# A change to a kernel

A Trainium2 kernel in raw Bass. Each change is traced through the code before it is run; then its result is given, and at the end why.

## The inputs

From the reference program:

~~~python
kernel_name = 'mk_gnn_resnorm_d4_gnn_r16_e42ae9'
~~~

The reference program's inputs, by name, type and shape:

~~~text
x: float32 [6250, 128]
src: int32 [100000]
dst: int32 [100000]
edge_attr_4: float32 [100000, 4]
edge_attr_8: float32 [100000, 8]
node_vec1: float32 [6250, 1]
L0_gnn_w_lin1_s: float32 [32, 32]
L0_gnn_w_lin1_v: float32 [32, 32]
L0_gnn_fc_w1: float32 [8, 64]
L0_gnn_fc_w2: float32 [64, 128]
L0_gnn_w_lin2_s: float32 [64, 32]
L0_gnn_w_lin2_v: float32 [64, 32]
L1_gnn_W0: float32 [128, 256]
L1_gnn_b0: float32 [256]
L1_gnn_W1: float32 [256, 256]
L1_gnn_b1: float32 [256]
L1_gnn_W2: float32 [256, 256]
L1_gnn_b2: float32 [256]
L1_gnn_W3: float32 [256, 128]
L1_gnn_b3: float32 [128]
L1_gnn_a0: float32 [1]
L1_gnn_a1: float32 [1]
L1_gnn_a2: float32 [1]
L1_gnn_g0: float32 [256]
L1_gnn_beta0: float32 [256]
L1_gnn_g1: float32 [256]
L1_gnn_beta1: float32 [256]
L1_gnn_g2: float32 [256]
L1_gnn_beta2: float32 [256]
L2_gnn_W_self: float32 [128, 128]
L2_gnn_b_self: float32 [128]
L2_gnn_W_neigh: float32 [128, 128]
L2_gnn_b_neigh: float32 [128]
L3_gnn_W_src: float32 [128, 128]
L3_gnn_W_dst: float32 [128, 128]
L3_gnn_att_src: float32 [2, 64]
L3_gnn_att_dst: float32 [2, 64]
L3_gnn_bias: float32 [128]
L3_gnn_prelu_w: float32 [128]
~~~

## The kernel

This version passes the check below. Parts that the changes do not touch are left out, as marked.

~~~python
import numpy as np
import concourse.bass as bass
from concourse import mybir
from contextlib import ExitStack
F32 = mybir.dt.float32
I32 = mybir.dt.int32
F16 = mybir.dt.float16
U32 = mybir.dt.uint32
ALU = mybir.AluOpType
ACT = mybir.ActivationFunctionType
AX = mybir.AxisListType
P = 128
N = 6250
E = 100000
D = 128
# ... lines 16 to 18 left out
NB = NT + 1
# ... lines 20 to 26 left out
NCH = NG * G8
AG = 104
ACH = AG * G8
# ... lines 30 to 43 left out
LAST_KEY = float(1 << 23)
SPLIT_BITS = 13
SPLIT = float(1 << SPLIT_BITS)
# ... lines 47 to 53 left out
assert LEFT * P + P <= SPLIT
NSEG = NB // SEGT
HEADS, CH = 2, 64
# ... lines 57 to 60 left out
class Steps:
# ... lines 62 to 78 left out
    def wait(self, but=0):
        self.eng.wait_ge(self.c.sem, self.reached() - but)
class Chip:
    def __init__(self, nc, ctx):
        self.nc, self.ctx = nc, ctx
        sb = self.sb
        self.ps = ctx.enter_context(nc.psum_tensor("ps", [P, 8, 512], F32))
# ... lines 86 to 89 left out
        self.iota_b = sb("iota_b", [P, NB])
# ... lines 91 to 97 left out
        wide = {"dst": ACH, "src": NCH}
        self.idx = {k: sb(f"index_{k}", [P, wide[k]], I32) for k in ("dst", "src")}
        self.lo = {k: sb(f"place_{k}", [P, wide[k]]) for k in ("dst", "src")}
        self.bin_of = {k: sb(f"bin_of_{k}", [1, wide[k]], I32) for k in ("dst", "src")}
        self.order = {k: sb(f"order_{k}", [1, NB], I32) for k in ("dst", "src")}
        self.begin = {k: sb(f"left_begin_{k}", [1, NB], I32) for k in ("dst", "src")}
        self.valid = {k: sb(f"left_valid_{k}", [P, NT]) for k in ("dst", "src")}
        self.left_lo = {k: sb(f"left_place_{k}", [P, NT, 1 + (k == "dst")]) for k in ("dst", "src")}
        self.left = {k: sb(f"left_columns_{k}", [P, 1]) for k in ("dst", "src")}
        self.outside = sb("outside", [P, LEFT_GROUPS * G8])
        self.rows = sb("rows", [P, 2, G8, GW])
        self.hot = sb("hot", [P, 2, G8, P])
        self.pay = sb("pay", [P, 2, G8, PW])
        self.iota_c = self.hot[0:64, 0, :, :].rearrange("p j n -> p (j n)")[:, 0:NCH]
# ... lines 112 to 114 left out
        self.dve = sem("dve_step")
# ... lines 116 to 138 left out
def setup(c, A, s):
    nc = c.nc
    with nc.Block() as block:
        @block.gpsimd
        def _(pool):
# ... lines 144 to 148 left out
            pool.affine_select(out=c.ident[:, :], in_=c.ident[:, :], compare_op=ALU.not_equal, fill=1.0,
                               base=0, pattern=[[-1, P]], channel_multiplier=1)
            pool.affine_select(out=c.upper[:, :], in_=c.upper[:, :], compare_op=ALU.is_ge, fill=1.0,
                               base=0, pattern=[[-1, P]], channel_multiplier=1)
            pool.iota(c.iota[:, :], pattern=[[1, P]], base=0, channel_multiplier=0,
                      allow_small_or_imprecise_dtypes=True)
            pool.iota(c.iota_b[:, :], pattern=[[1, NB]], base=0, channel_multiplier=0,
                      allow_small_or_imprecise_dtypes=True)
            pool.iota(c.iota_c[:, :], pattern=[[1, NCH]], base=0, channel_multiplier=0,
                      allow_small_or_imprecise_dtypes=True)
            pool.iota(c.own[:, :], pattern=[[0, 1]], base=0, channel_multiplier=1,
# ... lines 160 to 162 left out
        def _(dve):
            st = Steps(dve, c.dve)
            st(dve.memset(s.key["dst"][:, :], PADKEY))
            st(dve.memset(s.key["src"][:, :], PADKEY))
# ... lines 167 to 171 left out
            st(dve.memset(s.pos["src"][:, :], 0.0))
# ... lines 173 to 177 left out
            st(dve.tensor_scalar(s.tie[:, :], c.iota_b[:, :], float(NT), LAST_KEY, ALU.is_ge, ALU.mult))
            st(dve.tensor_scalar(s.tie_col, c.own[:, :], float(NT), LAST_KEY, ALU.is_ge, ALU.mult)).wait()
            st(dve.tensor_tensor(s.tie[:, :], s.tie[:, :], c.iota_b[:, :], ALU.add))
            st(dve.tensor_tensor(s.tie_col, s.tie_col, c.own[:, :], ALU.add))
            st(dve.tensor_copy(c.pay[:, :, :, SRC], c.own[:, 0:1].unsqueeze(2).broadcast_to([P, 2, G8])))
        @block.sync
        def _(sp):
            sp.wait_ge(c.dve.sem, 2)
            for k in ("dst", "src"):
# ... lines 187 to 191 left out
def sort_dve(c, s, dve, k, banks):
    key, binf, lof, pos = s.key[k], s.binf, s.lof[k], s.pos[k]
# ... lines 194 to 197 left out
    value, ones, total = in_banks(banks[2]), c.ps[:, banks[1], 0:1], in_banks(banks[1])
    st = Steps(dve, c.dve)
    st(dve.tensor_scalar(s.ki[:, :], key[:, :], 7, None, ALU.arith_shift_right))
    st(dve.tensor_scalar(s.kl[:, :], key[:, :], P - 1, None, ALU.bitwise_and)).wait()
    st(dve.tensor_copy(binf[:, :], s.ki[:, :]))
    st(dve.tensor_copy(lof, s.kl[:, :])).wait()
    st(dve.tensor_scalar(s.kl[:, :], s.ki[:, :], 1, None, ALU.bitwise_and))
    st(dve.tensor_scalar(s.kh[:, :], s.ki[:, :], 1, None, ALU.arith_shift_right)).wait()
    st(dve.tensor_copy(s.odd, s.kl[:, :]))
    st(dve.tensor_copy(s.pair, s.kh[:, :])).wait()
    st(dve.tensor_scalar(value, split(s.odd), 1023.0, 1.0, ALU.mult, ALU.add))
    st(dve.memset(ones, 1.0)).wait()
    def masked(b):
        st(dve.scalar_tensor_tensor(split(masks[b % 3]), split(s.pair), float(b), value, ALU.is_equal, ALU.mult))
    def taken(b, but=0):
        c.hold(dve, c.dve, st.reached() - but)
        st(dve.copy_predicated(pos[:, :], masks[b % 3].bitcast(U32), runs[b % 2]))
        st(dve.tensor_copy(s.nch[:, b:b + 1], runs[b % 2][:, TC - 1:TC]))
    masked(0)
    for b in range(NB // 2):
        st.wait()
        st(dve.tensor_tensor_scan(runs[b % 2], ones.broadcast_to([P, TC]), masks[b % 3], 0.0, ALU.mult, ALU.add))
        if b + 1 < NB // 2:
            masked(b + 1)
        if b:
            taken(b - 1, 2 if b + 1 < NB // 2 else 1)
    taken(NB // 2 - 1)
    st.wait()
    st(dve.tensor_copy(s.ci[:, 0:NB // 2], s.nch[:, 0:NB // 2])).wait()
    st(dve.tensor_scalar(s.cj[:, 0:NB:2], s.ci[:, 0:NB // 2], 1023, None, ALU.bitwise_and))
    st(dve.tensor_scalar(s.cj[:, 1:NB:2], s.ci[:, 0:NB // 2], 10, None, ALU.arith_shift_right)).wait()
    st(dve.tensor_copy(s.cnt[:, :], s.cj[:, :])).wait()
    dve.sem_inc(s.counted.sem, 1)
    st(dve.tensor_copy(s.ki[:, :], pos[:, :])).wait()
    st(dve.tensor_scalar(s.kl[:, :], s.ki[:, :], 1023, None, ALU.bitwise_and))
    st(dve.tensor_scalar(s.kh[:, :], s.ki[:, :], 10, None, ALU.arith_shift_right)).wait()
    st(dve.tensor_copy(s.run[:, :], s.kl[:, :]))
    st(dve.tensor_copy(s.mask[:, :], s.kh[:, :])).wait()
    st(dve.tensor_tensor(s.mask[:, :], s.mask[:, :], s.run[:, :], ALU.subtract)).wait()
    st(dve.tensor_tensor(s.mask[:, :], s.mask[:, :], s.odd, ALU.mult)).wait()
    st(dve.tensor_tensor(pos[:, :], s.run[:, :], s.mask[:, :], ALU.add)).wait()
    sums = c.ps[:, banks[0], :]
    cols, full, ones_ = s.cols[k], s.nch, c.ones[0:NB, :]
    count, exc_f, exc_r, rank, f, r, start, end = s.col_i, *(cols[0:NB, i:i + 1] for i in range(7))
    dve.wait_ge(s.summed.sem, s.summed.n + 1)
    st(dve.tensor_copy(s.ci[:, :], sums[:, 0:NB]))
    st(dve.tensor_copy(count[:, 0:1], sums[0:NB, 2 * NB:2 * NB + 1]))
    st(dve.scalar_tensor_tensor(s.size_key[:, :], sums[:, 0:NB], 64.0, s.tie[:, :], ALU.mult, ALU.add))
    st(dve.scalar_tensor_tensor(s.key_col, sums[0:NB, 2 * NB:2 * NB + 1], 64.0, s.tie_col[0:NB, :], ALU.mult,
                                ALU.add)).wait()
    st(dve.tensor_scalar(s.below, s.size_key[0:NB, :], s.key_col, None, ALU.is_gt))
    st(dve.tensor_scalar(s.cj[:, :], s.ci[:, :], 7, None, ALU.arith_shift_right))
    st(dve.tensor_scalar(count[:, 1:2], count[:, 0:1], 7, None, ALU.arith_shift_right))
    st(dve.tensor_scalar(count[:, 2:3], count[:, 0:1], P - 1, None, ALU.bitwise_and)).wait()
    st(dve.tensor_copy(cols[0:NB, 3:5], count[:, 1:3])).wait()
    st(dve.tensor_scalar(s.full_of, ones_, f, None, ALU.mult))
# ... lines 254 to 281 stand in the diff
    st(dve.scalar_tensor_tensor(past, low, -1.0, s.pos[k][:, t:t + n], ALU.add, ALU.add))
    st(dve.tensor_scalar(parts_i[:, 0, :], both_i, SPLIT_BITS, None, ALU.arith_shift_right))
    st(dve.tensor_scalar(parts_i[:, 1, :], both_i, int(SPLIT) - 1, None, ALU.bitwise_and)).wait()
    st(dve.tensor_copy(parts, parts_i)).wait()
    st(dve.scalar_tensor_tensor(step, parts[:, 0, :], float(P), parts[:, 1, :], ALU.mult, ALU.subtract))
    st(dve.tensor_tensor(place, past, parts[:, 1, :], ALU.add)).wait()
    st(dve.scalar_tensor_tensor(step, past, 0.0, step, ALU.is_lt, ALU.mult)).wait()
    if k == "dst":
        dve.tensor_tensor(s.pos_i[:, t:t + n], place, step, ALU.add).then_inc(s.located.sem, 1)
    else:
        st(dve.tensor_tensor(s.pos[k][:, t:t + n], place, step, ALU.add))
def ranked(c, s, dve, k, turn, banks):
    cols = s.cols[k]
    exc_f, exc_r, rank, f, r, start, end = (cols[0:NB, i:i + 1] for i in range(7))
    st = Steps(dve, c.dve)
    st(dve.tensor_copy(cols[0:NB, 0:3], c.ps[0:NB, banks[1], 2 * NB + 1:2 * NB + 4])).wait()
    st(dve.tensor_tensor(start, exc_f, c.left[k][0:NB, :], ALU.add))
    st(dve.tensor_scalar(s.of_rank, c.iota_b[0:NB, :], rank, None, ALU.is_equal)).wait()
    st(dve.tensor_tensor(end, start, f, ALU.add))
    st(dve.tensor_scalar(s.past[0:NB, :], c.iota_c[0:NB, :], start, None, ALU.is_ge)).wait()
    st(dve.scalar_tensor_tensor(s.past[0:NT, :], c.iota_c[0:NT, :], end[0:NT, :], s.past[0:NT, :], ALU.is_lt,
                                ALU.mult)).wait()
    dve.sem_inc(s.passed.sem, 1)
    listed = c.ps[:, banks[2], :]
    dve.wait_ge(s.binned.sem, s.binned.n + turn + 1)
    st(dve.tensor_copy(c.order[k][0:1, :], listed[0:1, 0:NB]))
    st(dve.tensor_copy(c.begin[k][0:1, :], listed[0:1, NB:2 * NB]))
    st(dve.tensor_scalar(c.valid[k][:, :], listed[:, 2 * NB:2 * NB + NT], c.own[:, 0:1], None, ALU.is_gt))
    for i, bank in enumerate((banks[3], banks[0])):
        st(dve.tensor_copy(c.bin_of[k][0:1, i * (NCH // 2):(i + 1) * (NCH // 2)], c.ps[0:1, bank, 0:NCH // 2]))
    if k == "dst":
        st(dve.tensor_scalar(c.outside[:, :], c.iota[:, 0:LEFT_GROUPS * G8], c.left[k][:, 0:1], OUTSIDE, ALU.is_lt,
                             ALU.mult))
def sort_pe(c, s, pe, k, banks):
    pe.wait_ge(s.counted.sem, s.counted.n + 1)
    sums, ranks = c.ps[:, banks[0], :], c.ps[:, banks[1], :]
    pe.matmul(sums[:, 0:NB], c.ones[:, :], s.cnt[:, :], start=True, stop=True)
    pe.matmul(sums[:, NB:2 * NB], c.upper[:, :], s.cnt[:, :], start=True, stop=True)
    pe.matmul(sums[0:NB, 2 * NB:2 * NB + 1], s.cnt[:, :], c.ones[:, 0:1], start=True, stop=True).then_inc(s.summed.sem, 1)
    pe.wait_ge(s.ended.sem, s.ended.n + 1)
    pe.matmul(ranks[:, 0:NB], s.full_of, s.below, start=True, stop=True)
    pe.matmul(ranks[:, NB:2 * NB], s.rest_of, s.below, start=True, stop=True)
    pe.matmul(ranks[:, 2 * NB:2 * NB + 1], s.rest_of, c.ones[0:NB, 0:1], start=True, stop=True)
    pe.matmul(ranks[0:NB, 2 * NB + 1:2 * NB + 2], s.below, s.cols[k][0:NB, 3:4], start=True, stop=True)
    pe.matmul(ranks[0:NB, 2 * NB + 2:2 * NB + 3], s.below, s.cols[k][0:NB, 4:5], start=True, stop=True)
    pe.matmul(ranks[0:NB, 2 * NB + 3:2 * NB + 4], s.below, c.ones[0:NB, 0:1], start=True, stop=True).then_inc(s.turned.sem, 1)
def ranked_pe(c, s, pe, k, turn, banks):
    pe.wait_ge(s.passed.sem, s.passed.n + turn + 1)
    listed = c.ps[:, banks[2], :]
    pe.matmul(listed[0:1, 0:NB], c.own[0:NB, 0:1], s.of_rank, start=True, stop=True)
    pe.matmul(listed[0:1, NB:2 * NB], s.cols[k][0:NB, 1:2], s.of_rank, start=True, stop=True)
    pe.matmul(listed[:, 2 * NB:3 * NB], s.rest_of, s.of_rank, start=True, stop=True)
    half = NCH // 2
    for i, bank in enumerate((banks[3], banks[0])):
        last = pe.matmul(c.ps[0:1, bank, 0:half], c.own[0:NB, 0:1], s.past[0:NB, i * half:(i + 1) * half],
                         start=True, stop=True)
    last.then_inc(s.binned.sem, 1)
# ... lines 339 to 344 left out
def fields(c, s, dve, index, place, of_index, of_place):
    st = Steps(dve, c.dve)
    st(dve.tensor_copy(s.run[:, :], s.key[index][:, :])).wait()
    st(dve.scalar_tensor_tensor(of_index, s.run[:, :], float(PADKEY), s.run[:, :], ALU.is_lt, ALU.mult))
    st(dve.tensor_copy(of_place, s.lof[place])).wait()
def sort_dst(c, A, s, table):
# ... lines 351 to 355 left out
    with nc.Block() as block:
        @block.vector
        def _(dve):
            sort_dve(c, s, dve, "dst", (4, 5, 6, 7))
            fields(c, s, dve, "src", "dst", s.ends[:, :, 0], s.ends[:, :, 1])
# ... lines 361 to 380 left out
        def _(sp):
            sp.dma_start(c.x[:, 0:NT - 1, :], tiles(A["x"][0:(NT - 1) * P, :], NT - 1, D)).then_inc(s.x_loaded.sem, 16)
            sp.dma_start(c.x[0:LASTN, NT - 1, :], A["x"][(NT - 1) * P:N, :]).then_inc(s.x_loaded.sem, 16)
            for dst, src in s.first_weights:
                sp.dma_start(dst, src).then_inc(s.x_loaded.sem, 16)
            sp.dma_start(s.attr[:, 0:TC - 1, :], A["ea4_main"]).then_inc(s.attr_loaded.sem, 16)
            sp.dma_start(s.attr[0:TAIL, TC - 1, :], A["ea4_tail"]).then_inc(s.attr_loaded.sem, 16)
            for dst, src in s.weights:
                sp.dma_start(dst, src).then_inc(c.load.sem, 16)
# ... lines 390 to 429 left out
    return len(range(r, total, per))
def after(i, h, by=1, per=2, total=NG):
    q = i * per + h + by
    return (q // per, q % per) if q < total else None
def first(i):
    return isinstance(i, int) and i == 0
def at(q, per, start, n):
    if isinstance(q, int):
        return slice(q * per + start, q * per + start + n)
    return bass.ds(q * per + start, n)
def scatter_dst(c, A, s):
    nc = c.nc
    m = s.m
    turns = SCG + 1
    size = lambda q: G8 if q < SCG else REST
    used_by = lambda r, before: len(range(r, before, RING))
    spare = c.rows[:, :, :, :].rearrange("p h j w -> p (h j w)")[:, 0:2 * G8 * PW].rearrange(
        "p (h j w) -> p h j w", h=2, j=G8)
    slot = lambda q: c.pay[:, q % RING, :, :] if q % RING < 2 else spare[:, q % RING - 2, :, :]
    hid = s.prod[0:64, :, :].rearrange("p j a -> p (j a)")[:, 0:2048].rearrange("p (h b n) -> p h b n", h=2, b=2)
    width = lambda q, b: min(512, size(q) * P - 512 * b)
    with nc.Block() as block:
        @block.sync
        def _(sp):
            for q in range(turns):
                if q >= 2:
                    sp.wait_ge(m.h_mm.sem, m.h_mm.n + 2 * (q - 1))
                sp.dma_start(s.ea8[:, q % 2, 0:size(q) * P if q < SCG else E - SCG * G8 * P],
                             A["ea8"][:, q * G8 * P:min((q + 1) * G8 * P, E)]).then_inc(m.ea[q % 2].sem, 16)
        @block.tensor
        def _(pe):
            def hidden(q):
                pe.wait_ge(m.ea[q % 2].sem, m.ea[q % 2].n + 16 * (q // 2 + 1))
                for b in range(2):
                    if q:
                        pe.wait_ge(m.silu.sem, m.silu.n + 2 * q + b - 1)
                    pe.matmul(c.ps[0:64, b, 0:width(q, b)], s.fc1[:, :], s.ea8[:, q % 2, 512 * b:512 * b + width(q, b)],
                              start=True, stop=True).then_inc(m.h_mm.sem, 1)
            def weights(q):
                for b in range(2):
                    pe.wait_ge(m.silu.sem, m.silu.n + 2 * q + b + 1)
                    if q:
                        pe.wait_ge(m.copied.sem, m.copied.n + 2 * q + b - 1)
                    for j in range(min(4, size(q) - 4 * b)):
                        last = pe.matmul(c.ps[:, 2 + b, j * P:(j + 1) * P], hid[:, q % 2, b, j * P:(j + 1) * P],
                                         s.fc2[:, :], start=True, stop=True)
                    last.then_inc(m.w_mm.sem, 1)
            hidden(0)
            for q in range(turns):
                if q + 1 < turns:
                    hidden(q + 1)
                weights(q)
                if q == RING:
                    ranked_pe(c, s, pe, "dst", 0, (4, 5, 6, 7))
                if q == SCG // 2:
                    sort_pe(c, s, pe, "src", (4, 5, 6, 7))
                    ranked_pe(c, s, pe, "src", 1, (4, 5, 6, 7))
# ... lines 487 to 499 stand in the diff
            st(dve.scalar_tensor_tensor(s.run[:, :], s.run[:, :], float(PADKEY), s.run[:, :], ALU.is_lt, ALU.mult)).wait()
            st(dve.scalar_tensor_tensor(s.vsrc, s.run[:, :], 256.0, s.lof["src"], ALU.mult, ALU.add)).wait()
            st(dve.tensor_scalar(s.vsrc, s.vsrc, 1.0, None, ALU.add)).wait()
            for part in s.clear_early:
                st(dve.memset(part, 0.0))
        @block.scalar
        def _(act):
            def silu(q):
                for b in range(2):
                    act.wait_ge(m.h_mm.sem, m.h_mm.n + 2 * q + b + 1)
                    if q >= 2:
                        act.wait_ge(m.w_mm.sem, m.w_mm.n + 2 * (q - 2) + b + 1)
                    nc.scalar.activation(hid[:, q % 2, b, 0:width(q, b)], c.ps[0:64, b, 0:width(q, b)],
                                         ACT.Silu).then_inc(m.silu.sem, 1)
            def payload(q):
                n, pay = size(q), slot(q)
                if q >= RING:
                    act.wait_ge(m.sc[q % RING].sem, m.sc[q % RING].n + 16 * G8 * used_by(q % RING, q))
                nc.scalar.activation(pay[:, 0:n, EV:EV + 3], s.attr[:, q * G8:q * G8 + n, 1:4], ACT.Copy)
                nc.scalar.activation(pay[:, 0:n, SRC:SRC + 2], s.ends[:, q * G8:q * G8 + n, :], ACT.Copy)
                for b in range(2):
                    k = min(4, n - 4 * b)
                    act.wait_ge(m.w_mm.sem, m.w_mm.n + 2 * q + b + 1)
                    w4 = c.ps[:, 2 + b, :].rearrange("p (j a t u) -> p j a t u", j=4, a=2, t=2)
                    to = pay[:, 4 * b:4 * b + k, 0:P].rearrange("p j (a t u) -> p j a t u", a=2, t=2)
                    nc.scalar.activation(to[:, :, :, 1, :], w4[:, 0:k, :, 1, :], ACT.Copy)
                    for j in range(k):
                        last = nc.scalar.activation(to[:, j, :, 0, :], w4[:, j, :, 0, :], ACT.Copy,
                                                    scale=s.attr[:, q * G8 + 4 * b + j, 0:1])
                    last.then_inc(m.copied.sem, 1)
            act.wait_ge(s.prefilled.sem, s.prefilled.n)
            act.wait_ge(s.attr_loaded.sem, s.attr_loaded.n)
            silu(0)
            for q in range(turns):
                if q + 1 < turns:
                    silu(q + 1)
                payload(q)
        @block.gpsimd
        def _(pool):
            pool.wait_ge(s.prefilled.sem, s.prefilled.n)
            for q in range(turns):
                if q * G8 in CUT:
                    c.hold(pool, s.located, s.located.n + CUT.index(q * G8) + 1)
                c.hold(pool, m.copied, m.copied.n + 2 * q + 2)
                for j in range(size(q)):
                    t = q * G8 + j
                    pool.indirect_dma_start(s.dst_rows, bass.IndirectOffsetOnAxis(ap=s.pos_i[:, t:t + 1], axis=0),
                                            slot(q)[:, j, :], None).then_inc(m.sc[q % RING].sem, 16)
            for r in range(RING):
                pool.wait_ge(m.sc[r].sem, m.sc[r].n + 16 * sum(size(q) for q in range(r, turns, RING)))
    for x in (m.h_mm, m.silu, m.w_mm, m.copied):
        x.n += 2 * turns
    for h in range(2):
        m.ea[h].n += 16 * len(range(h, turns, 2))
    end_sort(s)
    end_ranked(s)
# ... lines 556 to 558 left out
def keep_src(c, s):
    nc = c.nc
    with nc.Block() as block:
        @block.vector
        def _(dve):
            st = Steps(dve, c.dve)
            st(dve.tensor_copy(s.kept_place, s.pos["src"]))
# ... lines 566 to 572 left out
    st = Steps(dve, c.dve)
# ... lines 574 to 585 left out
def hide_src(c, s, dve):
    st = Steps(dve, c.dve)
    st(dve.tensor_scalar(c.outside[:, :], c.iota[:, 0:LEFT_GROUPS * G8], c.left["src"][:, 0:1], OUTSIDE, ALU.is_lt,
                         ALU.mult)).wait()
    hide(c, st, "src")
def join_src(c, s, dve):
    v, st = c.nc.vector, Steps(dve, c.dve)
    spare = s.sum_i.bitcast(F32)
    st(v.tensor_scalar(s.size_key[:, 0:1], c.own[:, :], 256.0, None, ALU.mult)).wait()
    st(v.tensor_scalar(spare, s.sums[:, :], 0.0, s.size_key[:, 0:1], ALU.is_equal, ALU.mult)).wait()
    st(v.tensor_tensor(s.sums[:, :], s.sums[:, :], spare, ALU.add)).wait()
    st(v.tensor_copy(s.sum_i, s.sums[:, :])).wait()
    st(v.tensor_scalar(c.idx["src"][:, :], s.sum_i, 8, None, ALU.arith_shift_right))
    st(v.tensor_scalar(s.sum_i, s.sum_i, 255, None, ALU.bitwise_and)).wait()
    v.tensor_scalar(c.lo["src"][:, :], s.sum_i, -1.0, None, ALU.add).then_inc(s.joined.sem, 1)
# ... lines 601 to 616 left out
def lay_places(c, act, bank=PLACES):
# ... lines 618 to 620 left out
def one_hot(c, h, places):
    c.nc.vector.tensor_tensor(c.hot[:, h, :, :], c.ps[:, PLACES, 0:P].unsqueeze(1).broadcast_to([P, G8, P]),
                              places.broadcast_to([P, G8, P]), ALU.is_equal).then_inc(c.hot_ready.sem, 1)
# ... lines 624 to 651 left out
class Begin:
    def __init__(self, c, k, eng):
        self.c, self.k, self.eng, self.vals = c, k, eng, {}
    def __call__(self, k, n=7):
        if k % n == 0:
            _, self.vals[k // n] = self.c.nc.values_load_multi_w_load_instructions(
                self.c.begin[self.k][0:1, k:k + n], engines=[self.eng], min_val=0, max_val=NT * (P - 1),
                skip_runtime_bounds_check_because="the sort makes them from the counts of the bins")
# ... lines 660 to 684 left out
def messages(c, s, table, layer):
# ... lines 686 to 693 left out
    bank = lambda q, j: item(q * G8 + j) % ahead
# ... lines 695 to 697 left out
    with nc.Block() as block:
# ... lines 699 to 767 left out
        def _(pool):
# ... lines 769 to 776 left out
            pool.iota(s.wide, pattern=[[1, NCH]], base=0, channel_multiplier=0, allow_small_or_imprecise_dtypes=True)
            pool.iota(s.narrow, pattern=[[1, P]], base=0, channel_multiplier=0, allow_small_or_imprecise_dtypes=True)
        @block.vector
        def _(dve):
            def hot(i, r):
# ... lines 782 to 786 left out
                if q < LEFT_GROUPS:
                    places = s.hidden[:, q % 2, :].unsqueeze(2)
                    nc.vector.tensor_tensor(places, s.pay4[:, r, :, LO:LO + 1],
                                            c.outside[:, q * G8:(q + 1) * G8].unsqueeze(2), ALU.add).then_inc(m.masked.sem, 1)
                    dve.wait_ge(m.masked.sem, m.masked.n + q + 1)
                one_hot(c, r % 2, places)
            def products(i, r, b, step):
# ... lines 794 to 813 left out
                elif step == 2:
                    nc.vector.tensor_tensor(s.prod4[:, js, 1:4, 0:MUL], scaled_in(b, 0, 0),
                                            g[:, :, 0:1, :].broadcast_to([P, 4, 3, MUL]), ALU.mult)
                elif step == 3:
                    nc.vector.tensor_tensor(s.prod4[:, js, 1:4, MUL:2 * MUL],
                                            w[:, 1, :, :].unsqueeze(2).broadcast_to([P, 4, 3, MUL]), g[:, :, 1:4, :], ALU.mult)
# ... lines 820 to 830 left out
            def reduce(i, r):
                q = RING * i + r
                bins = load_bins(c, mybir.EngineType.DVE, "dst", q)
                products(i, r, 1, 0)
                for j in range(4):
                    layer.dve(dve, q * G8 + j)
                    add(q, j, bins[j])
                    products(i, r, 1, j + 1)
                if after(i, r, 1, RING):
                    hot(*after(i, r, 1, RING))
                    products(*after(i, r, 1, RING), 0, 0)
                for j in range(4, G8):
                    layer.dve(dve, q * G8 + j)
                    add(q, j, bins[j])
# ... lines 845 to 847 left out
            hot(0, 0)
# ... lines 849 to 854 left out
        def _(pe):
            def product(i, r):
                q = RING * i + r
                pe.wait_ge(c.hot_ready.sem, q + (c.hot_ready.n + 1))
                for j in range(G8):
# ... lines 860 to 863 left out
                    pe.matmul(c.ps[:, bank(q, j), 0:AU], c.hot[:, r % 2, j, :],
# ... lines 865 to 915 left out
class Order:
    def __init__(self, c, k, eng):
        self.c, self.k, self.eng, self.vals = c, k, eng, {}
    def load(self, k, n=7):
        if k % n == 0:
            _, self.vals[k // n] = self.c.nc.values_load_multi_w_load_instructions(
                self.c.order[self.k][0:1, k:k + n], engines=[self.eng], min_val=0, max_val=NB - 1,
                skip_runtime_bounds_check_because="the order of the bins from 0 to NB - 1")
# ... lines 924 to 927 left out
class ConvLayer:
# ... lines 929 to 955 left out
    def act(self, act, t):
# ... lines 957 to 975 left out
        if k is not None:
# ... lines 977 to 980 left out
            act.activation(to, s.layer_u[:, k % 4, :], ACT.Relu, scale=-1.0).then_inc(m.cut.sem, 1)
            act.wait_ge(m.cut.sem, m.cut.n + k + 1)
# ... lines 983 to 1035 left out
    def end(self):
        c, m = self.c, self.s.m
        c.store.n += 16 * (NT + 2)
        for x in (m.staged, m.turned, m.back, m.multiplied, m.taken, m.moments, m.fed, m.rooted, m.inverted, m.centred,
                  m.shifted, m.cut, m.powered, m.joined, m.part):
            x.n += NT
class MessageLayer:
    behind = dict(stage=10, turn=12, back=20, multiply=22, measure=24, gather=25, root=35, invert=37, shift=38, normal=50,
                  store=52)
    after = 60
    def __init__(self, c, s, table):
# ... lines 1047 to 1050 left out
        self.sums = s.ex2[0][:, 0:2 * AW].rearrange("p (r w) -> p r w", r=2)
# ... lines 1052 to 1055 left out
    def pe(self, pe, t):
        c, s, m = self.c, self.s, self.s.m
        k = self.due(t, "turn")
        if k is not None:
# ... lines 1060 to 1062 left out
            for a in range(2):
                last = pe.transpose(c.ps[:, 2, a * P:(a + 1) * P], self.sums[:, k % 2, a * P:(a + 1) * P], c.ident[:, :])
# ... lines 1065 to 1074 left out
    def act(self, act, t):
        c, s, m = self.c, self.s, self.s.m
        k = self.due(t, "stage")
        if k is not None:
# ... lines 1079 to 1082 left out
            act.activation(self.sums[:, k % 2, 0:AU], flat2(c.acc[:, self.act_order(k), 0:AU]),
# ... lines 1084 to 1089 left out
        if k is not None:
            act.activation(s.nt[:, k, 1:2], self.sums[:, k % 2, AU - 1:AU], ACT.Sqrt, bias=c.ones[:, 0:1])
# ... lines 1092 to 1144 left out
class ResidualLayer:
# ... lines 1146 to 1173 left out
    def act(self, act, t):
        c, s, m = self.c, self.s, self.s.m
        k = self.due(t, "stage")
        if k is not None:
# ... lines 1178 to 1185 left out
            act.activation(flat2(c.acc[:, b, :]), c.ones[:, 0:1].broadcast_to([P, AW]), ACT.Copy,
                           scale=0.0).then_inc(m.cut.sem, 1)
# ... lines 1188 to 1197 left out
    def dve(self, dve, t):
# ... lines 1199 to 1201 left out
        if k is not None:
            self.dve_order.load(k)
            dve.wait_ge(m.multiplied.sem, m.multiplied.n + k + 1)
            dve.tensor_tensor(w(k).unsqueeze(1), c.ps[:, 7:8, 0:D], c.x[:, self.dve_order(k), :],
# ... lines 1206 to 1219 left out
        if k is not None:
            dve.wait_ge(m.inverted.sem, m.inverted.n + k + 1)
            dve.tensor_scalar(c.x[:, self.dve_order(k), :], w(k).unsqueeze(1), c.mv[:, k, 0:1], c.rstd[:, k:k + 1],
# ... lines 1223 to 1234 left out
    def end(self):
        c, m = self.c, self.s.m
        c.store.n += 16 * (NT + 1)
        for x in (m.staged, m.cut, m.turned, m.back, m.multiplied, m.taken, m.moments, m.fed, m.rooted, m.inverted, m.part):
            x.n += NT
class MeanLayer:
    behind = dict(count=0, share=1, stage=3, turn=5, multiply=7, take=9, add=10, measure=11, gather=12, root=13, invert=15,
                  normal=16, turn_node=18, multiply_node=20, rows=22)
    def __init__(self, c, s, table):
        self.c, self.s, self.table = c, s, table
        self.act_order = Order(c, "src", mybir.EngineType.Activation)
        self.dve_order = Order(c, "src", mybir.EngineType.DVE)
        self.sp_order = Order(c, "src", mybir.EngineType.SP)
        free = s.ex2[0]
        ring = lambda i, w: free[:, i * 256:i * 256 + 2 * w].rearrange("p (r w) -> p r w", r=2)
        self.sums, self.node, self.w, self.new = (ring(i, D) for i in range(4))
# ... lines 1251 to 1254 left out
    def pe(self, pe, t):
# ... lines 1256 to 1264 left out
        if k is not None:
# ... lines 1266 to 1268 left out
            pe.transpose(c.ps[:, 6, 0:P], self.sums[:, k % 2, :], c.ident[:, :])
# ... lines 1270 to 1285 left out
    def act(self, act, t):
        c, s, m = self.c, self.s, self.s.m
        k = self.due(t, "stage")
        if k is not None:
# ... lines 1290 to 1295 left out
            act.activation(self.sums[:, k % 2, :], flat2(c.acc[:, b, 0:D]), ACT.Copy,
                           scale=s.rcnt[:, k:k + 1]).then_inc(m.staged.sem, 1)
            act.wait_ge(m.staged.sem, m.staged.n + k + 1)
            act.activation(flat2(c.acc[:, b, 0:D + HEADS]), c.ones[:, 0:1].broadcast_to([P, D + HEADS]), ACT.Copy,
                           scale=0.0).then_inc(m.cut.sem, 1)
# ... lines 1301 to 1385 left out
    def end(self):
# ... lines 1387 to 1390 left out
        for x in (m.shifted, m.inverted, m.staged, m.cut, m.turned, m.back, m.multiplied, m.taken, m.joined, m.moments, m.fed,
                  m.rooted, m.centred, m.part, m.node_turned, m.node_back, m.node_multiplied, m.node_taken):
            x.n += NT
def aggregate(c, s, k, table, width, used, columns=(0, 0), before=None, slots=False, layer=None):
# ... lines 1395 to 1400 left out
    bank = lambda q, j: item(q * G8 + j) % ahead
# ... lines 1402 to 1407 left out
    with nc.Block() as block:
        @block.scalar
        def _(act):
# ... lines 1411 to 1432 left out
            if per and last_:
                act.wait_ge(m.placed.sem, m.placed.n + NG * per)
                for b in range(2):
                    last = nc.scalar.activation(s.sums[:, b * half:(b + 1) * half], c.ps[:, 4 + b, 0:half], ACT.Copy)
                last.then_inc(m.evicted.sem, 1)
        @block.gpsimd
        def _(pool):
# ... lines 1440 to 1447 left out
            if joins:
                pool.iota(s.iota_a, pattern=[[1, ACH]], base=0, channel_multiplier=0, allow_small_or_imprecise_dtypes=True)
        @block.vector
        def _(dve):
            if before:
                before(c, s, dve)
            def column(q, r, j):
# ... lines 1455 to 1457 left out
                nc.vector.tensor_scalar(s.col_hot[:, z, :], s.wide, s.columns[:, 1, at(q, per, n0 + j, 1)], float(COLUMN),
# ... lines 1459 to 1461 left out
            def hot(i, r):
# ... lines 1463 to 1465 left out
                one_hot(c, r % 2, c.lo[k][:, at(q, G8, 0, G8)].unsqueeze(2))
            def reduce(i, r):
                q = RING * i + r
                numbers = load_bins(c, mybir.EngineType.DVE, k, q)
                for j in range(G8):
# ... lines 1471 to 1480 left out
                    if j == half_group - 1 and after(i, r, 1, RING):
                        hot(*after(i, r, 1, RING))
# ... lines 1483 to 1485 left out
            hot(0, 0)
# ... lines 1487 to 1493 left out
        def _(pe):
# ... lines 1495 to 1502 left out
            def product(i, r):
                q = RING * i + r
                pe.wait_ge(c.hot_ready.sem, q + (c.hot_ready.n + 1))
                for j in range(G8):
# ... lines 1507 to 1511 left out
                    pe.matmul(c.ps[:, bank(q, j), 0:used], c.hot[:, r % 2, j, :], row_of(c, s, r, j, used),
# ... lines 1513 to 1530 left out
        def _(sp):
# ... lines 1532 to 1536 left out
            if joins:
                sp.wait_ge(s.joined.sem, s.joined.n + 1)
                sp.dma_start(tiles(s.left_places, STASH * half_group, 1),
                             c.lo["src"][:, 0:STASH * half_group].unsqueeze(2), allow_slow_non_contiguous=True).then_inc(m.sent.sem, 16)
                of_src = Begin(c, "src", mybir.EngineType.SP)
            if slots:
                sp.wait_ge(m.slotted.sem, m.slotted.n + 1)
            for b in range(NT + late):
                if b < NT:
                    left_load(c, s, sp, b, left_rows, begins_of_left(b))
                    if joins:
                        if b == 0:
                            sp.wait_ge(m.sent.sem, m.sent.n + 16)
                        sp.dma_start(c.left_lo["src"][:, b, :], s.left_places[of_src(b), :]).then_inc(m.sent.sem, 16)
# ... lines 1551 to 1579 left out
def slots_dve(c, s, dve):
    v, m, st = c.nc.vector, s.m, Steps(dve, c.dve)
# ... lines 1582 to 1588 left out
    st(v.tensor_scalar(s.slot_full, c.ones[0:NT, :], float(P), None, ALU.mult))
    st(v.tensor_scalar(s.slot_own, c.ones[0:NT, :], own[0:NT, :], None, ALU.mult))
    st(v.tensor_scalar(s.slot_cut, c.ones[0:NT, :], r, -float(P), ALU.mult, ALU.add)).wait()
    st(v.tensor_tensor(end, start, f, ALU.add))
    st(v.tensor_scalar(whole_row, whole_row, float(P), None, ALU.mult))
    st(v.tensor_scalar(past[0:NT, :], s.iota_a[0:NT, :], start, None, ALU.is_ge)).wait()
    st(v.scalar_tensor_tensor(left_row, end, -float(P), exc_r, ALU.mult, ALU.add))
# ... lines 1596 to 1600 left out
    st(v.scalar_tensor_tensor(row.rearrange("p (a t) -> p a t", a=2), s.iota_a[0:1, :].rearrange("p (a t) -> p a t", a=2),
                              float(P), rows, ALU.mult, ALU.add)).wait()
    v.tensor_scalar(s.slot_row, row, float((NCH - 1) * P), None, ALU.min).then_inc(m.slotted.sem, 1)
    st(v.tensor_scalar(c.lo["dst"][:, :].rearrange("p (a t) -> p a t", a=2), c.ps[:, 6:8, 0:half], own[:, 0:1], OUTSIDE,
                       ALU.is_le, ALU.mult)).wait()
    dve.sem_inc(m.listed.sem, 1)
    dve.wait_ge(m.listed.sem, m.listed.n + 4)
    bins = s.bin_all[:, :].rearrange("p (a t) -> p a t", a=2)
    st(v.tensor_copy(bins, c.ps[:, 4:6, 0:half]))
    st(v.memset(s.new_bin[:, :], 1.0)).wait()
    st(v.tensor_copy(c.bin_of["dst"][0:1, :], s.bin_all[0:1, :]))
# ... lines 1612 to 1634 left out
    v.tensor_copy(c.idx["dst"][:, :], s.slot_of[:, :, 0])
    v.tensor_tensor(c.lo["dst"][:, :], c.lo["dst"][:, :], s.slot_of[:, :, 1], ALU.add)
def over(row, n):
    return row.unsqueeze(1).broadcast_to([P, n, row.shape[1]])
CUTS = (0, 8, 16, 24, 32, 40, 45, NT)
NCUT = len(CUTS) - 1
ROOT_GUESS = float(0x5f3759df)
# ... lines 1642 to 1671 left out
def cut_moments(c, s, st, g, width, sign=1.0):
# ... lines 1673 to 1680 left out
    st.wait(but=1)
    st(v.tensor_tensor(mo, mo, mo, ALU.mult))
    st(v.tensor_scalar(mean, mean, 0.5 * sign, None, ALU.mult)).wait(but=1)
# ... lines 1684 to 1702 left out
def final_glue(c, s, out):
# ... lines 1704 to 1706 left out
    sums = heads(c.acc[:, :, 0:D + HEADS])
    den = sums[:, :, :, CH]
# ... lines 1709 to 1713 left out
    full = tiles(out[0:(NT - 1) * P, :], NT - 1, D)
    with nc.Block() as block:
        @block.scalar
        def _(act):
            def divided(g):
                if g >= 3:
                    act.wait_ge(m.joined.sem, m.joined.n + g - 2)
                for k in range(CUTS[g], CUTS[g + 1]):
                    to = ratio(g)[:, k - CUTS[g], :].rearrange("p (h u) -> p h u", h=HEADS)
                    for h in range(HEADS):
                        last = nc.scalar.activation(to[:, h, :], sums[:, k, h, 0:CH], ACT.Copy,
# ... lines 1725 to 1740 left out
        def _(dve):
# ... lines 1742 to 1747 left out
            for g in range(NCUT + 1):
# ... lines 1749 to 1756 left out
                if t:
                    st.wait(but=len(old[0:3]))
                    st(v.scalar_tensor_tensor(u, a, 0.0, over(s.prelu[:, :], n), ALU.min, ALU.mult))
                measure(old[3:])
                if t:
                    st.wait(but=len(old[3:]))
# ... lines 1763 to 1778 left out
        def _(sp):
            for g in range(NCUT):
                to = min(CUTS[g + 1], NT - 1)
                sp.wait_ge(m.part.sem, m.part.n + g + 1)
                sp.dma_start(full[:, CUTS[g]:to, :], c.x[:, CUTS[g]:to, :]).then_inc(c.store.sem, 16)
# ... lines 1784 to 1789 left out
def attend(c, s, table):
# ... lines 1791 to 1796 left out
    bank = lambda j: (5, 6, 4)[j % 3]
# ... lines 1798 to 1800 left out
    hot_of = lambda r: c.hot[:, r, :, :] if r < 2 else s.hot_more[:, r - 2, :, :]
    heads = lambda ap: ap.rearrange("p j (h u) -> p j h u", h=HEADS)
    with nc.Block() as block:
# ... lines 1804 to 1862 left out
        def _(dve):
            st = Steps(dve, c.dve)
            def hot(i, r):
# ... lines 1866 to 1868 left out
                nc.vector.tensor_tensor(hot_of(r), c.ps[:, places, 0:P].unsqueeze(1).broadcast_to([P, G8, P]),
                                        c.lo["dst"][:, at(q, G8, 0, G8)].unsqueeze(2).broadcast_to([P, G8, P]),
# ... lines 1871 to 1881 left out
            def running_max(i, r, step):
# ... lines 1883 to 1891 left out
                elif step == 1:
                    st(nc.vector.tensor_tensor(ou[:, 0], top[:, 0:G8, :], pen.unsqueeze(2).broadcast_to([P, G8, HEADS]),
# ... lines 1894 to 1904 left out
            def weigh(i, r):
# ... lines 1906 to 1918 left out
                nc.vector.tensor_tensor(wt[:, :, :, 0:CH], rows[:, :, :, 0:CH],
                                        weight8.unsqueeze(3).broadcast_to([P, G8, HEADS, CH]),
# ... lines 1921 to 1932 left out
            def body(i, r):
# ... lines 1934 to 1936 left out
                if nxt(i, r, 2):
                    hot(*nxt(i, r, 2))
# ... lines 1939 to 1944 left out
                bins = load_bins(c, mybir.EngineType.DVE, "dst", q)
                for j in range(G8):
                    if nxt(i, r) and j < 5:
                        running_max(*nxt(i, r), j)
                    add(q, r, j, bins[j])
            wait_places(c, dve)
            hot(0, 0)
# ... lines 1952 to 1959 left out
            hot(0, 1)
# ... lines 1961 to 2044 left out
        @block.scalar
        def _(act):
            act.wait_ge(c.load.sem, c.load.n)
            nc.scalar.activation(s.sig[:, :], s.sig[:, :], ACT.Exp, scale=-1.0).then_inc(s.m.rooted.sem, 1)
        @block.vector
        def _(dve):
            st = Steps(dve, c.dve)
            dve.wait_ge(c.load.sem, c.load.n)
            st(v.tensor_scalar(s.fc1[:, :], s.fc1[:, :], 8 ** -0.5, None, ALU.mult))
            st(v.tensor_scalar(s.fc2[:, :], s.fc2[:, :], SILU_NORM * 64 ** -0.5, None, ALU.mult))
            scale = 0.25 * (2 * MUL) ** -0.5
            st(v.tensor_scalar(s.lin2[:, :], s.lin2[:, :], scale, None, ALU.mult)).wait()
            st(v.tensor_scalar(s.lin2[0:MUL, 0:MUL], s.lin2[0:MUL, 0:MUL], 3 ** -0.5, None, ALU.mult))
            heads = lambda ap: ap.rearrange("p (h u) -> p h u", h=HEADS)
            of = heads(s.wg[:, 0:D + HEADS])
            st(v.tensor_tensor(heads(s.attw[:, 0, :]), of[:, :, 0:CH], heads(s.att[:, 0, :]), ALU.mult))
            st(v.tensor_tensor(s.attw[:, 1, :], s.wdst[:, :], s.att[:, 1, :], ALU.mult)).wait()
            st(v.tensor_reduce(of[:, :, CH], heads(s.attw[:, 0, :]), AX.X, ALU.add))
            st(v.tensor_reduce(s.wg[:, D + HEADS:D + 2 * HEADS], heads(s.attw[:, 1, :]), AX.X, ALU.add))
            st.wait()
            st(v.memset(s.attw[:, :, :], 0.0)).wait()
            st(v.tensor_copy(s.attw[:, 0, 0:MUL], s.lin2[:, 0:MUL]))
            for i, a in enumerate((0, 1, 1)):
                to = s.attw[:, a, MUL:D].rearrange("p (u i) -> p i u", i=3)[:, i, :]
                st(v.tensor_copy(to, s.lin2[:, (i + 1) * MUL:(i + 2) * MUL]))
            dve.wait_ge(s.m.rooted.sem, s.m.rooted.n + 1)
            st(v.tensor_scalar(s.sig[:, :], s.sig[:, :], 1.0, None, ALU.add)).wait()
            st(v.reciprocal(s.sig[:, :], s.sig[:, :])).wait()
            for l in range(3):
                w, a = s.w[l][:, :], s.sig[:, l:l + 1]
                st(v.tensor_scalar(w, w, a, None, ALU.mult))
                st(v.tensor_scalar(s.b[l][:, :], s.b[l][:, :], a, None, ALU.mult))
    s.m.rooted.n += 1
class Scratch:
    pass
def gnn(nc, A, out, upto=None):
    with ExitStack() as ctx:
        c = Chip(nc, ctx)
        s = Scratch()
        sb = c.sb
        flat = c.acc[:, :, :].rearrange("p n w -> p (n w)")
        at_ = [0]
        def lay(width, dt=F32):
            a = flat[:, at_[0]:at_[0] + width]
            at_[0] += width
            return a if dt is F32 else a.bitcast(dt)
        s.key = {k: lay(TC, I32) for k in ("dst", "src")}
        s.lof = {k: lay(TC) for k in ("dst", "src")}
        s.pos = {"dst": lay(TC)}
        s.binf = lay(TC)
        s.mask, s.run = lay(TC), lay(TC)
        s.ki = lay(TC, I32)
        s.mask2, s.run2 = lay(TC), lay(TC)
        s.kl, s.kh = s.mask2.bitcast(I32), s.run2.bitcast(I32)
        s.pair, s.odd = lay(TC), lay(TC)
        s.cleared = at_[0]
        s.pos["src"], s.vsrc, s.pos_i = lay(TC), lay(TC), lay(TC, I32)
# ... lines 2102 to 2108 stand in the diff
        s.ends = s.fld[:, :, :].rearrange("p t w -> p (t w)")[:, 4 * TC:6 * TC].rearrange("p (t w) -> p t w", w=2)
        s.pay4 = s.fld[:, :, :].rearrange("p t w -> p (t w)")[:, 0:4 * G8 * PW].rearrange(
            "p (r j w) -> p r j w", r=4, j=G8)
        s.cnt, s.nch, s.inc, s.exc = (sb(n, [P, NB]) for n in ("bin_count", "bin_chunks", "bin_end", "bin_start"))
        s.size_key = sb("size_key", [P, NB])
        s.ci, s.cj = (sb(n, [P, NB], I32) for n in ("bin_count_i", "bin_chunks_i"))
        s.cols = {k: sb(f"bin_columns_{k}", [P, 8]) for k in ("dst", "src")}
        small = sb("bin_small", [P, 8])
        s.col_i, s.key_col, s.tie_col = small[0:NB, 0:3].bitcast(I32), small[0:NB, 3:4], small[:, 4:5]
        hot0, hot1 = (c.hot[0:64, h, :, :].rearrange("p j n -> p (j n)") for h in range(2))
        s.past = hot1[:, 0:NCH]
        s.full_of, s.below, s.of_rank = hot0[0:NB, NCH:NCH + P], hot0[0:NB, NCH + P:NCH + P + NB], \
            hot0[0:NB, NCH + P + NB:NCH + P + 2 * NB]
        s.rest_of = hot1[0:NB, NCH:NCH + P]
        s.hot_v = sb("hot_v", [P, G8, 3, P])
        s.prod = sb("prod", [P, G8, AW])
        s.prod4 = s.prod[:, :, 0:8 * MUL].rearrange("p j (g u) -> p j g u", g=4)
        s.ex = s.hot_v[:, :, :, :].rearrange("p j a n -> p (j a n)")[:, 0:2 * SEGT * HID].rearrange(
            "p (g n w) -> p g n w", g=2, n=SEGT)
        s.hot_t = s.prod[:, :, :].rearrange("p j a -> p (j a)")[:, 0:G8 * P].rearrange("p (j n) -> p j n", j=G8)
        s.ea8 = s.hot_v[0:8, :, :, :].rearrange("p j a n -> p (j a n)")[:, 0:2 * G8 * P].rearrange(
            "p (h n) -> p h n", h=2)
        s.hid = s.prod[0:64, :, :].rearrange("p j a -> p (j a)")[:, 0:1024].rearrange("p (b n) -> p b n", b=2)
        s.wt = c.pay[:, 0, :, 0:D + HEADS]
        s.z = c.pay[:, 1, :, 0:HEADS]
        s.u = sb("u", [P, 2, HID])
        s.dot = s.u[:, :, :].rearrange("p a n -> p (a n)")[:, 0:4 * 3 * MUL].rearrange(
            "p (j a u) -> p j a u", j=4, a=3)
        s.ut = sb("ut", [P, 2, 4 * P])
        s.ut4 = s.ut[:, :, :].rearrange("p a n -> p (a n)").rearrange("p (r n) -> p r n", r=4)
        s.ex2 = (s.hot_v[:, :, :, :].rearrange("p j a n -> p (j a n)"),
                 c.pay[:, :, :, :].rearrange("p h j w -> p (h j w)"))
        s.st6 = sb("st6", [P, NB, 6])
        fld = s.fld[:, :, :].rearrange("p t w -> p (t w)")
        s.new_bin, s.bin_all = fld[:, 0:ACH], fld[:, 2 * ACH:3 * ACH]
        s.slot_row, s.slot_f = fld[0:1, ACH:2 * ACH].bitcast(I32), fld[0:1, 0:ACH]
        s.iota_a = fld[0:64, 3 * ACH:4 * ACH]
        left = 4 * NCH + NCH // 2 + P // 2
        assert left <= 4 * ACH + 2 * HID and left + 2 * HID + 2 * P <= 6 * TC
        left = 6 * TC - 2 * HID - 2 * P
        assert left >= 4 * ACH
        s.left_rows = fld[:, left:left + 2 * HID].rearrange("p (r w) -> p r w", r=2)
        s.left_hot = fld[:, left + 2 * HID:left + 2 * HID + 2 * P].rearrange("p (r n) -> p r n", r=2)
        s.u4 = s.u[:, :, :].rearrange("p a n -> p (a n)").rearrange("p (r n) -> p r n", r=4)
        kept = c.pay[:, :, :, :].rearrange("p h j w -> p (h j w)")
        s.kept_place, s.kept_value = (kept[:, i * TC:(i + 1) * TC] for i in range(2))
        s.left_products = kept[:, 2 * TC:2 * TC + 2 * AU].rearrange("p (r w) -> p r w", r=2)
        s.hidden = kept[:, 2 * TC + 2 * AU:2 * TC + 2 * AU + 2 * G8].rearrange("p (r j) -> p r j", r=2)
        s.slot_of = kept[:, 0:2 * ACH].rearrange("p (t w) -> p t w", w=2)
        s.columns = fld[:, 0:4 * NCH].rearrange("p (k t) -> p k t", k=4)
        s.sums = fld[:, 0:NCH]
        s.sum_i = fld[:, 2 * NCH:3 * NCH].bitcast(I32)
        s.wide = fld[:, 4 * NCH:4 * NCH + NCH // 2].bitcast(F16)
        s.narrow = fld[:, 4 * NCH + NCH // 2:4 * NCH + NCH // 2 + P // 2].bitcast(F16)
        free = s.prod[:, :, :].rearrange("p j a -> p (j a)")
        s.kept_i, s.col_h = (free[:, i * TC:(i + 1) * TC].bitcast(I32) for i in range(2))
        s.slot_rest = free[0:NT, 0:ACH]
# ... lines 2166 to 2210 left out
        each = lambda ap: ap.partition_broadcast(P)
        halves = lambda t: t[:, :].rearrange("p (a n) -> p a n", a=2)
        s.first_weights = [(s.lin1[0:MUL, 0:MUL], A["L0_gnn_w_lin1_s"])]
        s.weights = [(s.fc1[:, :], A["L0_gnn_fc_w1"]), (s.fc2[:, :], A["L0_gnn_fc_w2"]),
# ... lines 2215 to 2221 left out
                     (s.b3[:, :], each(A["L1_gnn_b3"])),
                     (s.wself[:, :], A["WsT"]), (s.wneigh[:, :], A["WnT"]),
                     (s.bself[:, :], each(A["L2_gnn_b_self"])), (s.bneigh[:, :], each(A["L2_gnn_b_neigh"])),
                     (s.wg[:, 0:D + HEADS].rearrange("p (h u) -> p h u", h=HEADS)[:, :, 0:CH],
                      A["L3_gnn_W_src"].rearrange("k (h u) -> k h u", h=HEADS)), (s.wdst[:, :], A["L3_gnn_W_dst"]),
                     (s.att[:, 0, :], each(A["L3_gnn_att_src"].rearrange("h u -> (h u)"))),
                     (s.att[:, 1, :], each(A["L3_gnn_att_dst"].rearrange("h u -> (h u)"))),
                     (s.bias[:, :], each(A["L3_gnn_bias"])), (s.prelu[:, :], each(A["L3_gnn_prelu_w"]))]
        for i in range(3):
            s.first_weights += [(s.lin1[MUL + i:P:3, MUL * (i + 1):MUL * (i + 2)], A["L0_gnn_w_lin1_v"])]
            s.weights += [(s.b[i][:, :], each(A[f"L1_gnn_b{i}"])), (s.gain[i][:, :], each(A[f"L1_gnn_g{i}"])),
                          (s.shift[i][:, :], each(A[f"L1_gnn_beta{i}"])), (s.sig[:, i:i + 1], each(A[f"L1_gnn_a{i}"]))]
# ... lines 2234 to 2285 left out
        m.cut = c.sem("segment_cut")
# ... lines 2287 to 2298 left out
def run(c, A, s, out, tables, upto):
    nc = c.nc
    t0, t1, t2, t3, t4, t5, t6 = tables
    ps, acc, x = c.ps, c.acc, c.x
# ... lines 2303 to 2332 left out
    aggregate(c, s, "src", t5, D, D + 1, before=hide_src, slots=True, layer=MeanLayer(c, s, t6))
# ... lines 2334 to 2343 left out
def kernel(**inputs):
# ... lines 2345 to 2348 left out
    for k in ("dst", "src"):
# ... lines 2350 to 2365 left out
~~~

## The check

Each version is built for the chip and then run in the instruction-level simulator with its race detector on. The run must end, and the outputs must be finite and agree with the reference within bounds. A version can fail by a data race, a semaphore race, a deadlock, NaN or inf, wrong values, a read of memory that it has not written, or a refusal by the build. The simulator fills memory that was never written with NaN and refuses most reads of bytes that still belong to an earlier tile.

## Change 1, to the kernel above

~~~diff
--- before.py
+++ after.py
@@ -254,28 +254,33 @@
     st(dve.tensor_scalar(s.rest_of, ones_, r, None, ALU.mult)).wait()
     dve.sem_inc(s.ended.sem, 1)
     st(dve.tensor_copy(full[:, :], s.cj[:, :])).wait()
-    st(dve.scalar_tensor_tensor(s.base[:, :], full[:, :], -float(P), sums[:, NB:2 * NB], ALU.mult, ALU.add))
+    bins, base, both = sort_rows(c, banks)
+    st(dve.tensor_copy(bins, c.iota_b[:, :]))
+    st(dve.scalar_tensor_tensor(base, full[:, :], -float(P), sums[:, NB:2 * NB], ALU.mult, ALU.add))
     ranks = c.ps[:, banks[1], :]
     dve.wait_ge(s.turned.sem, s.turned.n + 1)
     st(dve.tensor_scalar(c.left[k][:, :], ranks[:, 2 * NB:2 * NB + 1], 1.0 / P, None, ALU.mult)).wait()
     st(dve.scalar_tensor_tensor(s.inc[:, :], ranks[:, 0:NB], c.left[k][:, 0:1], full[:, :], ALU.add, ALU.add)).wait()
-    st(dve.scalar_tensor_tensor(s.both[:, :], s.inc[:, :], SPLIT, ranks[:, NB:2 * NB], ALU.mult, ALU.add)).wait()
-def positions(c, s, dve, k, cut):
+    st(dve.scalar_tensor_tensor(both, s.inc[:, :], SPLIT, ranks[:, NB:2 * NB], ALU.mult, ALU.add)).wait()
+def sort_rows(c, banks):
+    return (c.ps[:, banks[1], 128 + i * NB:128 + (i + 1) * NB] for i in range(3))
+def positions(c, s, dve, k, cut, banks):
     t, n = CUT[cut], CUT[cut + 1] - CUT[cut]
     st = Steps(dve, c.dve)
     area = lambda i: s.tab[:, i * MAXCUT * NB:i * MAXCUT * NB + n * NB].rearrange("p (t b) -> p t b", b=NB)
     small = lambda i, of=1: s.tab[:, 3 * MAXCUT * NB + i * MAXCUT:3 * MAXCUT * NB + (i + of) * MAXCUT]
     hot, one_, two_ = area(0), area(1), area(2)
+    bins, base, wide = sort_rows(c, banks)
     each = lambda row: row.unsqueeze(1).broadcast_to([P, n, NB])
     low, both, past, both_i = (small(i)[:, 0:n] for i in range(4))
     both_i = both_i.bitcast(I32)
     parts_i = small(4, 2).bitcast(I32).rearrange("p (a t) -> p a t", a=2)[:, :, 0:n]
     parts = small(6, 2).rearrange("p (a t) -> p a t", a=2)[:, :, 0:n]
     step, place = small(8)[:, 0:n], small(9)[:, 0:n]
-    st(dve.tensor_tensor(hot, s.binf[:, t:t + n].unsqueeze(2).broadcast_to([P, n, NB]), each(c.iota_b[:, :]),
+    st(dve.tensor_tensor(hot, s.binf[:, t:t + n].unsqueeze(2).broadcast_to([P, n, NB]), each(bins),
                          ALU.is_equal)).wait()
-    st(dve.tensor_tensor(two_, hot, each(s.both[:, :]), ALU.mult))
-    st(dve.tensor_tensor(one_, hot, each(s.base[:, :]), ALU.mult)).wait(but=1)
+    st(dve.tensor_tensor(two_, hot, each(wide), ALU.mult))
+    st(dve.tensor_tensor(one_, hot, each(base), ALU.mult)).wait(but=1)
     st(dve.tensor_reduce(both, two_, AX.X, ALU.add)).wait(but=1)
     st(dve.tensor_reduce(low, one_, AX.X, ALU.add)).wait(but=1)
     st(dve.tensor_copy(both_i, both)).wait()
@@ -487,13 +492,13 @@
         @block.vector
         def _(dve):
             for cut in range(NCUTS):
-                positions(c, s, dve, "dst", cut)
+                positions(c, s, dve, "dst", cut, (4, 5, 6, 7))
                 if cut == EARLY - 1:
                     ranked(c, s, dve, "dst", 0, (4, 5, 6, 7))
             sort_dve(c, s, dve, "src", (4, 5, 6, 7))
             ranked(c, s, dve, "src", 1, (4, 5, 6, 7))
             for cut in range(NCUTS):
-                positions(c, s, dve, "src", cut)
+                positions(c, s, dve, "src", cut, (4, 5, 6, 7))
             st = Steps(dve, c.dve)
             dve.wait_ge(c.dve.sem, c.dve.n)
             st(dve.tensor_copy(s.run[:, :], s.key["dst"][:, :])).wait()
@@ -2102,7 +2107,7 @@
         s.clear_early = (flat[:, 0:s.cleared], flat[:, at_[0]:NB * AW])
         s.clear_late = flat[:, s.cleared:at_[0]]
         s.tab = flat[:, TC * 6:TC * 13]
-        s.base, s.both, s.tie = lay(NB), lay(NB), lay(NB)
+        s.tie = lay(NB)
         assert at_[0] <= NB * AW
         s.fld = sb("fld", [P, TC, 6])
         s.attr = s.fld[:, :, :].rearrange("p t w -> p (t w)")[:, 0:4 * TC].rearrange("p (t w) -> p t w", w=4)
~~~

### Trace

1. The hunks, in order.
   - `sort_dve` tail: a new `bins` row is copied from `c.iota_b`. `base` and `both` become rows returned by `sort_rows(c, banks)`, in place of SBUF `s.base` and `s.both`.
   - `sort_rows`: three rows of NB columns in PSUM bank `banks[1]`, from column 128.
   - `positions`: takes `banks`, and reads `bins`, `wide` and `base` in three `tensor_tensor` calls.
   - `scatter_dst`: both calls of `positions` pass `(4, 5, 6, 7)`.
   - `gnn`: `lay` now gives only `s.tie`, so `at_[0]` ends 2·NB columns earlier.

2. Shapes and columns. N = 6250 and P = 128 give 49 node tiles; `NB = NT + 1` is then 50. The rows are columns 128:178, 178:228 and 228:278 of a 512-column bank. `sort_pe` writes `ranks` at 0:50, 50:100, 100:101 and 101:104. No bytes are shared with `ranks`, and the last column, 278, is inside the bank. `sort_rows` returns a generator of three items, and each use unpacks three, so the build meets no arity fault there.

3. Are the operands legal? The Trainium skill's PSUM page lets VectorE write 4-byte dtypes to PSUM and take at most one tensor input from it.
   - `tensor_copy(bins, c.iota_b[:, :])` has an SBUF input and an F32 output.
   - `base` takes `full` (SBUF, `s.nch`) and `sums` (PSUM).
   - `both` takes `s.inc` (SBUF) and `ranks` (PSUM).
   - In `positions`, `s.binf` and `hot` are in SBUF (`hot` is in `s.tab`), each beside one PSUM row.

   Every instruction has one PSUM tensor input at most; legality closes.

4. Are the rows written before they are read, under those names? `bins` and `base` are issued through `st`. The later `.wait()` on `c.left[k]`, then on `s.inc` and on `both`, waits for everything counted up to that point. `positions` for "dst" runs in a later block with the same `banks`, and for "src" it follows `sort_dve` in the same queue. The writer is present in both cases.

5. Do the rows survive until the last cut? For "dst", `ranked` comes between cuts, at `cut == EARLY - 1`. `ranked_pe` writes banks 6, 7 and 4 (`banks[2]`, `banks[3]`, `banks[0]`), not 5. `hidden` writes banks 0 and 1, `weights` banks 2 and 3. `sort_pe(c, s, pe, "src", ...)` writes bank 5 only after `s.counted` and `s.ended`, which DVE raises inside `sort_dve` for "src", after all the "dst" cuts. `memset(ones, 1.0)` in bank 5 also comes after those cuts on DVE, and each cut's chain of waits covers its reads of the rows. What runs between `sort_dst` and `scatter_dst` stands in lines left out and cannot be traced. A matmul with `start=True` clears bits, not data, so the rows do not lose their bytes to the `ranks` matmuls.

6. The `gnn` hunk: `s.tie` moves down to the offset that `s.base` had. `s.tab` is columns 6·TC to 13·TC, below `s.cleared`, while `tie` lies above `at_[0]` at that point, past `s.pos_i`. `clear_early` clears from the `at_[0]` taken before `tie` to the end, and its memsets come after both sorts have read `s.tie`. The assertion on `NB * AW` gets looser. No fault here.

7. Now order against the PE at the write of the rows. DVE in `sort_dve`:
   - `st(dve.tensor_scalar(s.rest_of, ones_, r, ...)).wait()`
   - `dve.sem_inc(s.ended.sem, 1)`
   - `st(dve.tensor_copy(full[:, :], s.cj[:, :])).wait()`
   - `st(dve.tensor_copy(bins, c.iota_b[:, :]))`, writing bank 5
   - `base`, writing bank 5
   - `dve.wait_ge(s.turned.sem, s.turned.n + 1)`

   PE in `sort_pe`: `pe.wait_ge(s.ended.sem, s.ended.n + 1)`, then six matmuls into `ranks = c.ps[:, banks[1], :]`, bank 5, the last one incrementing `s.turned`.

   Does anything order the two bank-5 writes on DVE against the six PE writes? The increment of `ended` precedes them on DVE, so it does not hold the PE back until they finish. The wait for `turned` follows them, so it does not hold DVE back until the matmuls finish. The `.wait()` after `full` is on DVE's own `c.dve` count. Between the increment and the wait the two engines are free to run together.

8. Is disjointness of columns enough? The Trainium skill's PSUM page says no: two engines accessing one bank and 32-partition quadrant together raise `PSUM_COLLISION`, TensorE write against a VectorE write included, even for disjoint columns, and it asks for guards by bank rather than by address. `bins` and `base` span all 128 partitions. `ranks[:, 0:NB]` has `s.full_of` of P columns as its stationary operand, so it also spans all 128 partitions. All four quadrants overlap.

9. Does the time really overlap? The PE is released by `ended`. DVE meanwhile does one 50-column copy, waits for its own completion, then issues the two 50-column writes. The PE has six F32 matmuls in that window. Overlap is likely, and no schedule is forbidden from it. For "src" the call is printed: `sort_pe(c, s, pe, "src", (4, 5, 6, 7))` against `sort_dve(c, s, dve, "src", (4, 5, 6, 7))`, both bank 5. For "dst" the PE call is in left-out lines, but DVE uses the same bank tuple.

10. Did the earlier version have this pair? Its `base` went to SBUF and its only PSUM access in that window was a read of `sums`, bank 4, while the PE wrote bank 5. Its first DVE access to bank 5 there was the read of `ranks` after `turned`. So the unordered same-bank pair is new.

11. The third write, `both`, comes after the wait for `turned`, and the next PE work of `ranked_pe` is in banks 6, 7 and 4 after `passed`. Reads in `positions` of bank 5 meet no printed PE write in that bank. Only `bins` and `base` are exposed.

12. Weighing: legality, space, lifetimes and values hold on the printed lines. The one fault is the unordered DVE write of `bins` and `base` into bank 5 beside the PE's `ranks` matmuls, between `s.ended` and `s.turned`. The bytes are disjoint, so values could survive a check that looks at bytes only. With bank conflicts counted as races, the forecast is a PSUM bank conflict met in the sort.

Verdict before the run: it fails with a data race (chance of passing: 13 in 100).

### Result

The version failed with a data race.

~~~text
PsumBankConflict: PSUM bank conflict (core 0): DVE WRITE(ps) and the earlier PE WRITE(ps) both use PSUM bank 5, partitions 0-31, and nothing orders them: the earlier instruction is PE instruction #106 and engine DVE is only synchronized with PE instructions through #103.
Prior Instruction I-615 :  PE Matmult out=[dt.float32@ps_set+2660:[[4096, 128], [1, 1]]] in=[dt.float32@ones_set:[[128, 50], [1, 1]], dt.float32@hot_set+1808:[[2048, 50], [1, 128]]] start_tensor_calc=True stop_tensor_calc=True tile_size=(64, 128) tile_position=(0, 0) 
Current Instruction I-345 : DVE TensorCopy wait:S[dve_step]>=150 out=[dt.float32@ps_set+2688:[[4096, 128], [1, 50]]] in=[dt.float32@iota_b_set:[[50, 128], [1, 50]]]  update:S[dve_step]++1
~~~

## Trying a fix

Step 7 found this. Offset +2660 of I-615 is bank 5, column 100: PE's third `ranks` matmul, #106. I-345, at +2688, is `bins` at column 128, with DVE ordered only through #103, the last `sums` matmul. Both row writes must follow the existing `turned` wait.

~~~diff
--- before.py
+++ after.py
@@ -256,8 +256,8 @@
     st(dve.tensor_copy(full[:, :], s.cj[:, :])).wait()
     bins, base, both = sort_rows(c, banks)
+    ranks = c.ps[:, banks[1], :]
+    dve.wait_ge(s.turned.sem, s.turned.n + 1)
     st(dve.tensor_copy(bins, c.iota_b[:, :]))
     st(dve.scalar_tensor_tensor(base, full[:, :], -float(P), sums[:, NB:2 * NB], ALU.mult, ALU.add))
-    ranks = c.ps[:, banks[1], :]
-    dve.wait_ge(s.turned.sem, s.turned.n + 1)
     st(dve.tensor_scalar(c.left[k][:, :], ranks[:, 2 * NB:2 * NB + 1], 1.0 / P, None, ALU.mult)).wait()
     st(dve.scalar_tensor_tensor(s.inc[:, :], ranks[:, 0:NB], c.left[k][:, 0:1], full[:, :], ALU.add, ALU.add)).wait()
~~~

The last of the six `ranks` matmuls raises `turned`, so both row writes now follow all PE writes to bank 5. `sums` in bank 4 stays intact until `ranked_pe`, which waits for `passed`, raised later. No count or space changes, and `left` still waits for both rows. The remaining risk is left-out work touching bank 5 between `sort_dst` and `scatter_dst`, which is unlikely because `ranked` already needs `ranks` to survive there. Chance of passing: 88 in 100.

The patched version passed the check.

The pass confirms that the `turned` wait placed before both row writes cures the fault in the check; the patched version was not run on a chip. The change stays whole; given up is the overlap of `bins` and `base` with the `ranks` matmuls. "Both row writes must follow the existing `turned` wait" is too strong: completed before `ended`, they would be ordered too. The forecast's remark on work between `sort_dst` and `scatter_dst` rests on left-out lines.

## Why change 1 failed

The rule is in the Trainium skill's PSUM page: accesses of two engines are kept apart by bank and quadrant, not by address. Before the change, `base` went to SBUF, and DVE's first access to the `ranks` bank in that window came after the `turned` wait. By that page a chip is harmed too whenever the accesses overlap: `PSUM_COLLISION`, and a colliding DVE write mostly dropped (not run).

The trace in hindsight. Step 2 slips, without effect: it calls 278 the last column, but 228:278 ends at column 277. Steps 7 and 8 hold and decided the case. The message confirms NB = 50, inferred in step 2 with the `NT` line left out, through the 50-column copy. Step 9 rests on left-out lines for the "dst" PE call, as it says. Step 5 rests on left-out lines for what runs between `sort_dst` and `scatter_dst`; the patched version, which keeps the same rows and readers, settles that doubt for the check only. Step 11's judgement that `both` is safe also holds there, since the repair leaves that line in place.

To carry over. When an SBUF scratch row moves into a PSUM bank, check each new read or write of it against every access by another engine to any columns of that bank and quadrant, and see that a semaphore orders the two, such as, here, a wait on the last matmul's increment before the write.
